# A change to a kernel

A Trainium2 kernel in raw Bass. Each change is traced through the code before it is run; then its result is given, and at the end why.

## The inputs

From the reference program:

~~~python
kernel_name = 'mk_adaln_ffn_d1_seqx_r4_5651e8'
_drawn_inputs = setup_inputs
def setup_inputs(seed: int=0):
    np.random.seed(seed)
    _w = jnp.asarray
    def _rec_inputs():
        import jax
        import jax.numpy as jnp
        _rk = jax.random.key(seed)
        x = 7.22e-05 + 1 * jax.random.normal(jax.random.fold_in(_rk, 1), (8, 512, 256), jnp.float32)
        _lenS = 512 - jax.random.randint(jax.random.fold_in(_rk, 7), (8,), 0, max(1, 512 // 4) + 1, jnp.int32)
        _lenS2 = 512 - jax.random.randint(jax.random.fold_in(_rk, 8), (8,), 0, max(1, 512 // 4) + 1, jnp.int32)
        cond_2048 = 0.997298 + 0.498944 * jax.random.normal(jax.random.fold_in(_rk, 11), (8, 512), jnp.float32)
        return (x, cond_2048)
    x, cond_2048 = _rec_inputs()
    def _L0_cond_setup():
        import jax, jax.numpy as jnp
        import numpy as np
        EPS_IN = 1e-05
        EPS_DM = 1e-08
        def _dcoef(weight, style):
            return jax.lax.rsqrt(jnp.einsum('oi,bi->bo', jnp.square(weight), jnp.square(style)) + EPS_DM)
        key = jax.random.key(seed)
        ks = jax.random.split(key, 7)
        B, S, H = (8, 256, 256)
        lim = 1.0 / np.sqrt(H)
        u = lambda k, shp: jax.random.uniform(k, shp, jnp.float32, -lim, lim)
        return {'x': jax.random.normal(ks[0], (B, S, H), jnp.float32), 'q_weight': u(ks[1], (H, H)), 'k_weight': u(ks[2], (H, H)), 'v_weight': u(ks[3], (H, H)), 'w_weight': u(ks[4], (H, H)), 'u_weight': u(ks[5], (H, H)), 'styles': jax.random.normal(ks[6], (B, 2 * H), jnp.float32) * 0.5 + 1.0, 'num_heads': 16}
    _L0_cond_all = _L0_cond_setup()
    _L0_cond_in = {k: v for k, v in _L0_cond_all.items() if k in ('q_weight', 'k_weight', 'v_weight', 'w_weight', 'u_weight')}
    del _L0_cond_all
    def _L0_ffn_setup():
        import jax, jax.numpy as jnp
        import numpy as np
        INT8_MAX = 127.0
        def _absmax_scale(x, axes):
            amax = jnp.max(jnp.abs(x), axis=axes, keepdims=True)
            return jnp.maximum(amax, 1e-12) / INT8_MAX
        key = jax.random.key(seed)
        k1, k2 = jax.random.split(key)
        lhs = jax.random.normal(k1, (4, 2048, 256), dtype=jnp.float32)
        rhs = jax.random.normal(k2, (256, 256), dtype=jnp.float32)
        return {'lhs': lhs, 'rhs': rhs}
    _L0_ffn_all = _L0_ffn_setup()
    _L0_ffn_in = {k: v for k, v in _L0_ffn_all.items() if k in ('rhs',)}
    del _L0_ffn_all
    return {'x': x, 'cond_2048': cond_2048, 'L0_cond_q_weight': _L0_cond_in['q_weight'], 'L0_cond_k_weight': _L0_cond_in['k_weight'], 'L0_cond_v_weight': _L0_cond_in['v_weight'], 'L0_cond_w_weight': _L0_cond_in['w_weight'], 'L0_cond_u_weight': _L0_cond_in['u_weight'], 'L0_ffn_rhs': _L0_ffn_in['rhs']}
def setup_inputs(seed=0):
    import zlib
    import numpy as np
    out = dict(_drawn_inputs(seed))
    spreads = {}
    factors = {}
    for name, (base, spread) in spreads.items():
        noise = np.random.default_rng([zlib.crc32(name.encode()), seed]).standard_normal(out[name].shape)
        drawn = base * np.exp(spread * noise) if base else spread * noise
        out[name] = jnp.asarray(drawn.astype(out[name].dtype))
    for name, factor in factors.items():
        out[name] = (out[name] * factor).astype(out[name].dtype)
    return out
~~~

## The kernel

This version passes the check below. Parts that the changes do not touch are left out, as marked.

~~~python
from contextlib import ExitStack
import concourse.bass as bass
from concourse import mybir
F32 = mybir.dt.float32
F32R = mybir.dt.float32r
BF16 = mybir.dt.bfloat16
I32 = mybir.dt.int32
ALU = mybir.AluOpType
ACT = mybir.ActivationFunctionType
AX = mybir.AxisListType
P = 128
INT8_MAX = 127.0
# ... lines 13 to 18 left out
WQ, WK, WV, WW, WU = range(5)
class Tally:
    def __init__(self):
        self.count = 0
# ... lines 23 to 29 stand in the diff
                [("q", a, 1), ("k", a, 1)],
                [("rhs", 0, 1), ("norms", a, 0)],
                [("fold", a, 0)],
                [("v", a, 0), ("rhs", 0, 2)]]
# ... lines 34 to 43 left out
    return [[("v", t, 1), ("v", t, 2)],
            [("v", t, 3), ("xt", a, 0), ("xt", a, 1)] + ([("yqt", y, 1)] if y >= 0 else []),
# ... lines 46 to 48 left out
            [("y", z, 1), ("norms", a, 0)],
            ffn[1] + [("fold", a, 0)],
            [("v", a, 0), ("yqt", z, 0)]]
def adaln_ffn_kernel(nc, x, cond, wq, wk, wv, ww, wu, rhs, out):
    B, S, H = x.shape
    NH, D = 16, H // 16
    KT = S // P
    HC = H // P
# ... lines 57 to 59 left out
    BIAS = NB * D
    ROWS = BIAS + 2
    HALF = P // 2
# ... lines 63 to 68 left out
    RING = 3
    NW = 3
    M_USES = NH * KT + 1
    STACK = 2 * 2 * NB * 16
# ... lines 73 to 81 stand in the diff
    USE = {key: n for n, key in enumerate(ORDER)}
    assert len(USE) == len(ORDER)
    zero_dram = nc.dram_tensor("zero_dram", (2, NP, S), F32).ap()
    rows_dram = nc.dram_tensor("rows_dram", (B, 3, H), F32).ap()
    ctx = ExitStack()
    with ctx:
        def sb(name, shape, dt=F32):
            return ctx.enter_context(nc.sbuf_tensor(name, shape, dt))
        def sem(name):
            return ctx.enter_context(nc.semaphore(name))
        ident = sb("ident", [P, P])
        ones = sb("ones", [P, P])
# ... lines 94 to 98 left out
        table = sb("table", [P, 1])
        first_batch = sb("first_batch", [B, P])
        qk_w = sb("qk_w", [P, 2, 2, HC, H], F32R)
        vs_w = sb("vs_w", [P, 2, HC, 2 * H], F32R)
# ... lines 103 to 114 left out
        rows = sb("rows", [P, 4, H])
# ... lines 116 to 122 left out
        norm_max = sb("norm_max", [P, 1])
        norm_row = sb("norm_row", [1, P])
# ... lines 125 to 154 left out
        demod_rows = o_n[:, :, :].rearrange("p k h -> p (k h)")[0:B, 0:3 * H].rearrange(
# ... lines 156 to 161 left out
        w_nat = [by_two[0][:, 0, :, :], by_two[0][:, 1, :, :], wv_nat[:, :, :], by_two[1][:, 0, :, :], by_two[1][:, 1, :, :]]
        rhs_nat = res[:, 0:HC, :]
        rhs_t = skip[:, 1, 0:HC, :]
        rhs_diag = skip[:, 1, HC, :].rearrange("p (c o) -> p c o", c=HC)
# ... lines 166 to 171 stand in the diff
        rhs_loaded, cond_loaded = sem("rhs_loaded"), sem("cond_loaded")
        first_x = [sem(f"first_x{i}") for i in range(2)]
        rows_stored, rows_loaded, style_loaded = sem("rows_stored"), sem("rows_loaded"), sem("style_loaded")
        x_loaded, res_loaded, pool_stored = sem("x_loaded"), sem("res_loaded"), sem("pool_stored")
        stack_loaded = [sem(f"stack_loaded{g}") for g in range(HC)]
        lane_loaded = [sem(f"lane_loaded{n}") for n in range(LANES)]
        shift_loaded = sem("shift_loaded")
        zero_loaded = [sem(f"zero_loaded{par}") for par in range(2)]
        pool_setup, const_ready = sem("pool_setup"), sem("const_ready")
        k_cleared = sem("k_cleared")
# ... lines 182 to 188 stand in the diff
        work_ready, work_freed = sem("work_ready"), sem("work_freed")
        wvs_ready, wd_ready = sem("wvs_ready"), sem("wd_ready")
        var_ready, rstd_ready, xn_ready, xt_ready = sem("var_ready"), sem("rstd_ready"), sem("xn_ready"), sem("xt_ready")
        hi_ready, low_ready, zero_stored = sem("hi_ready"), sem("low_ready"), sem("zero_stored")
        squares_ready, norms_summed, norms_ready = sem("squares_ready"), sem("norms_summed"), sem("norms_ready")
        flag_ready, fold_ready, v_ready = sem("flag_ready"), sem("fold_ready"), sem("v_ready")
        m_ready, m_freed = sem("m_ready"), sem("m_freed")
        shift_ready, last_stored = sem("shift_ready"), sem("last_stored")
        inverse_ready, demod_step = sem("inverse_ready"), sem("demod_step")
        st_ready, exp_done, pv_done, o_saved = sem("st_ready"), sem("exp_done"), sem("pv_done"), sem("o_saved")
        den_ready = sem("den_ready")
        o_normed, yq_ready, yqt_ready = sem("o_normed"), sem("yq_ready"), sem("yqt_ready")
        last_normed = sem("last_normed")
        res_ready, res_added = sem("res_ready"), sem("res_added")
        last_added, integers_t, product_t = sem("last_added"), sem("integers_t"), sem("product_t")
        dve_step = sem("dve_step")
        unit_ready, half_ready = sem("unit_ready"), sem("half_ready")
        spare = sem("spare")
# ... lines 207 to 214 left out
        def _(sp):
            def load_x(a):
                sp.dma_start(x_sb[:, :, :], x[a].rearrange("(k p) h -> p k h", p=P)).then_inc(x_loaded, 16)
                sp.dma_start(rows[:, 0, :], cond[a, 0:H].partition_broadcast(P)).then_inc(style_loaded, 16)
            def load_rows(a):
                sp.dma_start(rows[:, 1:4, :], rows_dram[a].partition_broadcast(P)).then_inc(rows_loaded, 16)
            def load_residual(z):
                sp.dma_start(x_res[:, :, :], x[z].rearrange("(k p) h -> p k h", p=P)).then_inc(res_loaded, 16)
            def wait(semaphore, value):
                sp.wait_ge(semaphore, value)
                sp.sem_inc(spare, 1)
# ... lines 226 to 230 left out
            def load_stack(a, n, part):
                g, is_k = n // 2, n % 2
                stack, which = (k_stack, K_PARTS) if is_k else (q_stack, Q_PARTS)
                wait((hi_ready, low_ready)[part], a * 4 + (n + 1))
                for j in range(NB):
                    if which[j] == part:
                        for e in range(2):
                            rows_of = slice(e * HALF + j * D, e * HALF + (j + 1) * D)
                            done = stack_loaded[g]
                            if a > 0:
                                done = lane_loaded[issued.count % LANES]
                                if issued.count >= LANES:
                                    wait(done, 16 * (issued.count // LANES))
                                issued.count += 1
                            sp.dma_start(stack[rows_of, a % 2, g * GP:(g + 1) * GP, :].bitcast(F32),
                                         parts[e * HALF:(e + 1) * HALF, n, part, :].bitcast(F32)).then_inc(done, 16)
            def load_shift(a):
                wait(flag_ready, a + 1)
                small = sp.value_load(flag[0:1, 0:1], min_val=0, max_val=1)
                with sp.If(small == 1):
                    sp.sem_inc(shift_loaded, SHIFT)
                with sp.Else():
# ... lines 253 to 255 left out
                    for j in range(2):
                        for e in range(2):
                            row = e * HALF + BIAS + j
                            sp.dma_start(q_stack[row:row + 1, a % 2, :, :].bitcast(F32),
                                         shift[e * NP:(e + 1) * NP, j, :].bitcast(F32)).then_inc(shift_loaded, 16)
                sp.nop()
            first = x[0].rearrange("(k p) h -> p k h", p=P)
            sp.dma_start(x_sb[:, 0:2, :], first[:, 0:2, :]).then_inc(first_x[0], 16)
            sp.dma_start(rows[:, 0, :], cond[0, 0:H].partition_broadcast(P)).then_inc(style_loaded, 16)
            sp.dma_start(x_sb[:, 2:4, :], first[:, 2:4, :]).then_inc(first_x[1], 16)
            sp.wait_ge(w_loaded[WK], 16)
            sp.wait_ge(first_x[0], 16)
            for m, w in ((WV, wv), (WW, ww), (WU, wu)):
                sp.dma_start(w_nat[m], w.rearrange("(c p) i -> p c i", p=P)).then_inc(w_loaded[m], 16)
            sp.dma_start(rhs_nat, rhs.rearrange("(c p) o -> p c o", p=P)).then_inc(rhs_loaded, 16)
            sp.wait_ge(xt_ready, 2)
            load_x(1)
            sp.wait_ge(q_cleared[0], 1)
            load_stack(0, 0, 0)
            load_stack(0, 0, 1)
            sp.wait_ge(k_cleared, 1)
# ... lines 277 to 285 stand in the diff
            sp.wait_ge(zero_stored, 16)
            for t in range(B):
                a, y = t + 1, t - 2
                if 2 <= a < B:
# ... lines 290 to 294 left out
                if a < B:
# ... lines 296 to 300 left out
                    if a + 1 < B:
                        wait(work_ready, USE[("xt", a, 1)] + 1)
                        load_x(a + 1)
                    for n in range(4):
                        for part in range(2):
                            load_stack(a, n, part)
# ... lines 307 to 310 left out
            for i in range(2):
                if i == 0:
                    sp.wait_ge(res_added, 2 * (B - 1) + 1)
                else:
                    sp.wait_ge(last_added, 1)
                sp.dma_start(out[B - 1, 2 * i * P:2 * (i + 1) * P, :].rearrange("(k p) h -> p k h", p=P),
                             res[:, 2 * i:2 * i + 2, :]).then_inc(last_stored, 16)
            sp.wait_ge(last_stored, 32)
            sp.wait_ge(pool_stored, 16 * (B - 1))
        @block.gpsimd
        def _(pool):
# ... lines 322 to 326 left out
            nc.gpsimd.memset(ones[:, :], 1.0).then_inc(const_ready, 1)
# ... lines 328 to 338 left out
            def inverse_root(a):
                pool.wait_ge(var_ready, a + 1)
                nc.gpsimd.tensor_tensor(rstd[:, :], var_eps[:, :], half[:, :].broadcast_to([P, KT]), ALU.pow
                                        ).then_inc(rstd_ready, 1)
# ... lines 343 to 365 left out
            def demodulate_output(b):
                if b == 0:
                    pool.wait_ge(first_rows, 1)
                else:
                    pool.wait_ge(rows_loaded, b * 16)
                for c in range(HC):
                    last = nc.gpsimd.tensor_tensor(w_demod[:, b % 2, c, :], ww_t[:, c, :], rows[:, 2, :], ALU.mult)
                last.then_inc(wd_ready, 1)
            def square(a, n):
                pool.wait_ge(hi_ready, a * 4 + (n + 1))
                nc.gpsimd.tensor_tensor(squares[:, n, :], parts[:, n, 0, :], parts[:, n, 0, :], ALU.mult
                                        ).then_inc(squares_ready, 1)
            def add_residual(z):
                pool.wait_ge(res_loaded, z * 16 + 16)
                for i in range(1 if z == B - 1 else 2):
                    two = slice(2 * i, 2 * i + 2)
# ... lines 382 to 384 left out
            def store(z):
                pool.wait_ge(res_added, z * 2 + 2)
                pool.sem_inc(spare, 1)
                nc.gpsimd.dma_start(out[z].rearrange("(k p) h -> p k h", p=P), res[:, :, :]).then_inc(pool_stored, 16)
            inverse_root(0)
            square(0, 0)
            square(0, 1)
# ... lines 392 to 400 stand in the diff
                if y >= 0:
                    pool.wait_ge(work_ready, USE[("y", y, 1)] + 1)
                demodulate_output(t)
                if a < B:
                    pool.wait_ge(fold_ready, a)
                    pool.sem_inc(spare, 1)
                    scale_values(a)
                    if a + 1 < B:
                        inverse_root(a + 1)
# ... lines 410 to 418 left out
        def _(act):
            act.dma_start(cond_nat, cond[:, :]).then_inc(cond_loaded, 16)
# ... lines 421 to 423 left out
            nc.scalar.activation(table[:, :], ones[:, 0:1], ACT.Sqrt)
# ... lines 425 to 428 left out
            def rounded(m, dst, done):
                nc.scalar.activation(dst, first_bank(m).rearrange("p (c o) -> p c o", c=HC), ACT.Copy).then_inc(done, 1)
# ... lines 431 to 433 left out
            def first_features(c):
                use = USE[("xt", 0, c)]
                act.wait_ge(work_ready, use + 1)
                nc.scalar.activation(x_t[:, 0, c, :], work[:, use % NW, :], ACT.Copy).then_inc(first_hi, 1)
# ... lines 438 to 450 left out
            def high_part(a, n):
# ... lines 452 to 456 left out
                else:
                    use = USE[("k" if n % 2 else "q", a, n // 2)]
                    bank = work[:, use % NW, :]
                    act.wait_ge(work_ready, use + 1)
                    wait_stack(act, a - 1, n // 2)
                scale = cols[:, a, n // 2:n // 2 + 1] if n % 2 == 0 else 1.0
                nc.scalar.activation(parts[:, n, 0, :], bank, ACT.Copy, scale=scale).then_inc(hi_ready, 1)
            def load_first_keys(n, j):
                for e in range(2):
                    rows_of = slice(e * HALF + j * D, e * HALF + (j + 1) * D)
                    act.dma_start(k_stack[rows_of, 0, n // 2 * GP:(n // 2 + 1) * GP, :].bitcast(F32),
                                  parts[e * HALF:(e + 1) * HALF, n, 0, :].bitcast(F32)).then_inc(stack_loaded[n // 2], 16)
            def exponentials(r):
                for u in (2 * r, 2 * r + 1):
# ... lines 471 to 474 left out
                    nc.scalar.activation(probs[:, r % RING, pair:pair + 2, :], scores[:, pair:pair + 2, :],
                                         ACT.Exp).then_inc(exp_done, 1)
            def save_first(pair):
# ... lines 478 to 480 left out
                nc.scalar.activation(o_raw[:, :], o_acc[:, :], ACT.Copy, scale=in_half[:, 0:1])
                nc.scalar.activation(den[:, :], o_acc[:, :], ACT.Copy, scale=in_half[:, 1:2]).then_inc(o_saved, 1)
            high_part(0, 0)
            high_part(0, 1)
            act.wait_ge(hi_ready, 2)
            act.wait_ge(k_cleared, 1)
            act.sem_inc(spare, 1)
            load_first_keys(1, 0)
            roots(slice(2 * HC, 5 * HC), 2)
# ... lines 490 to 504 stand in the diff
            for t in range(B):
                a = t + 1
                for i in range(SUPER):
# ... lines 508 to 518 left out
            for i in range(2):
                act.wait_ge(integers_t, i + 1)
                nc.scalar.activation(y_qt[:, :, 2 * i * P:2 * (i + 1) * P],
                                     scores[:, 2 + i, :].rearrange("p (c t) -> p c t", c=HC), ACT.Copy, bias=-MAGIC
                                     ).then_inc(yqt_ready, 1)
        @block.vector
        def _(dve):
            chain, taken = Tally(), Tally()
            def link(instruction):
                instruction.then_inc(dve_step, 1)
                chain.count += 1
                dve.wait_ge(dve_step, chain.count)
            def ready(*key):
                use = USE[key]
                assert use == taken.count, key
                taken.count += 1
                dve.wait_ge(work_ready, use + 1)
                return work[:, use % NW, :]
# ... lines 537 to 539 left out
            def modulate(a):
                dve.wait_ge(x_loaded, a * 16)
                dve.wait_ge(style_loaded, a * 16 + 16)
                link(nc.vector.tensor_tensor(x_sb[:, :, :], x_sb[:, :, :],
                                             rows[:, 0, :].unsqueeze(1).broadcast_to([P, KT, H]), ALU.mult))
            def measure():
                for k in range(KT):
                    last = nc.vector.bn_stats(stats[:, k, :], x_sb[:, k, :])
                link(last)
                dve.sem_inc(spare, 1)
                for k in range(KT):
                    last = nc.vector.bn_aggr(mv[:, k, :], stats[:, k, :])
                link(last)
                nc.vector.tensor_scalar(var_eps[:, :], mv[:, :, 1], EPS_NORM, None, ALU.add).then_inc(var_ready, 1)
            def normalise_x(a):
                dve.wait_ge(rstd_ready, a + 1)
                for k in range(KT):
                    last = nc.vector.tensor_scalar(x_sb[:, k, :], x_sb[:, k, :], mv[:, k, 0:1], rstd[:, k:k + 1],
                                                   ALU.subtract, ALU.mult)
                last.then_inc(xn_ready, 1)
            def features(a, c):
                split(x_t[:, 0, c, :], x_t[:, 1, c, :], ready("xt", a, c))
                dve.sem_inc(work_freed, 1)
                dve.sem_inc(xt_ready, 1)
            def low_part(a, n):
                g = n // 2
                bank = scores[:, n, :] if a == 0 else ready("k" if n % 2 else "q", a, g)
                dve.wait_ge(hi_ready, a * 4 + (n + 1))
                if n % 2:
                    nc.vector.tensor_tensor(parts[:, n, 1, :], bank, parts[:, n, 0, :], ALU.subtract
                                            ).then_inc(low_ready, 1)
                else:
                    nc.vector.scalar_tensor_tensor(parts[:, n, 1, :], bank, cols[:, a, g:g + 1],
                                                   parts[:, n, 0, :], ALU.mult, ALU.subtract
                                                   ).then_inc(low_ready, 1)
                if a > 0:
                    dve.wait_ge(low_ready, a * 4 + (n + 1))
                    dve.sem_inc(work_freed, 1)
            def skip_matrix(a):
                bank = ready("fold", a, 0).rearrange("p (c o) -> p c o", c=HC)
                split(vs_w[:, 0, :, H:2 * H], vs_w[:, 1, :, H:2 * H], bank)
                dve.sem_inc(work_freed, 1)
                dve.sem_inc(fold_ready, 1)
            def v_and_skip(b, k):
                both = ready("v", b, k)
                if k == 0 and b > 0:
                    dve.wait_ge(rows_loaded, b * 16)
                by_pair = "p (n j e d) -> p n j e d"
                for e in range(2):
                    nc.vector.tensor_tensor(
                        v_aug[:, k, :, e * D:(e + 1) * D].rearrange("p (n e j) d -> p n e j d", e=2, j=4)[:, :, e, :, :],
                        both[:, 0:H].rearrange(by_pair, e=2, j=4, d=D)[:, :, :, e, :],
                        rows[:, 1, :].rearrange(by_pair, e=2, j=4, d=D)[:, :, :, e, :], ALU.mult)
                nc.vector.tensor_tensor(skip[:, b % 2, k, :], both[:, H:2 * H], rows[:, 3, :], ALU.mult
                                        ).then_inc(v_ready, 1)
                dve.wait_ge(v_ready, b * KT + (k + 1))
# ... lines 596 to 606 stand in the diff
                link(nc.vector.tensor_reduce(bound[:, :], norm_prod[:, :, :], AX.XY, ALU.max))
                if a > 0:
                    dve.wait_ge(m_ready, a * M_USES)
                    dve.wait_ge(shift_loaded, a * SHIFT)
                nc.vector.tensor_scalar(flag[:, :], bound[:, :], SAFE_SCORE * SAFE_SCORE, None, ALU.is_le
                                        ).then_inc(flag_ready, 1)
            def row_shift(a):
                dve.wait_ge(flag_ready, a + 1)
                dve.sem_inc(spare, 1)
                small = dve.value_load(flag[0:1, 0:1], min_val=0, max_val=1)
                with dve.If(small == 1):
                    dve.sem_inc(m_freed, M_USES)
                with dve.Else():
                    for k in range(KT):
                        for h in range(NH):
                            n = k * NH + h
                            dve.wait_ge(m_ready, a * M_USES + (n + 1))
                            nc.vector.reduce_max(row_max[:, k, h:h + 1], work[:, n % NW, :], AX.X).then_inc(m_freed, 1)
                    dve.wait_ge(m_ready, a * M_USES + M_USES)
                    m_t = work[0:NH, 0, :]
                    nc.vector.tensor_scalar(shift[:, 0, :], m_t, -1.0, None, ALU.mult)
                    dve.drain()
                    nc.vector.scalar_tensor_tensor(shift[:, 1, :], m_t, -1.0, shift[:, 0, :], ALU.mult, ALU.subtract
                                                   ).then_inc(m_freed, 1)
                    dve.wait_ge(m_freed, a * M_USES + M_USES)
                    dve.sem_inc(spare, 1)
                dve.sem_inc(shift_ready, 1)
            def add_second(pair):
                dve.wait_ge(pv_done, KT * (2 * pair + 2))
                dve.wait_ge(o_saved, 2 * pair + 1)
                nc.vector.scalar_tensor_tensor(den[:, :], o_acc[:, :], in_half[:, 0:1], den[:, :], ALU.mult, ALU.add
# ... lines 638 to 660 left out
            def add_skip(z, i):
# ... lines 662 to 669 left out
                if z < B - 1:
                    dve.sem_inc(work_freed, 1)
# ... lines 672 to 691 left out
            def integers(z, i):
# ... lines 693 to 696 left out
                dve.sem_inc(work_freed, 1)
            def product(z, i):
# ... lines 699 to 711 left out
                if z < B - 1:
                    dve.sem_inc(work_freed, 1)
                dve.sem_inc(res_ready, 1)
            def right_features():
                link(nc.vector.tensor_copy(rhs_t[:, :, :], ready("rhs", 0, 0).rearrange("p (c k) -> p c k", c=HC)))
                dve.sem_inc(work_freed, 1)
# ... lines 718 to 728 left out
            def right_integers():
                nc.vector.tensor_scalar(rhs_q[:, :, :], ready("rhs", 0, 1).rearrange("p (c o) -> p c o", c=HC), MAGIC,
                                        None, ALU.subtract).then_inc(work_freed, 1)
            def right_scales():
                nc.vector.tensor_copy(rhs_scale_row[:, :], ready("rhs", 0, 2)[:, 0:H]).then_inc(work_freed, 1)
# ... lines 734 to 743 left out
            link(nc.vector.tensor_copy(cond_t[:, :, :], ready("cond", 0, 0)[:, 0:2 * HC * B].rearrange(
                "p (c b) -> p c b", b=B)))
            dve.sem_inc(work_freed, 1)
# ... lines 747 to 751 left out
            def sums(i, chunks):
# ... lines 753 to 756 left out
                dve.sem_inc(work_freed, 1)
# ... lines 758 to 760 left out
            for i in range(2):
                two = slice(2 * i, 2 * i + 2)
                dve.wait_ge(first_x[i], 16)
                link(nc.vector.tensor_tensor(x_sb[:, two, :], x_sb[:, two, :],
                                             rows[:, 0, :].unsqueeze(1).broadcast_to([P, 2, H]), ALU.mult))
# ... lines 766 to 772 left out
            sums(0, qk_chunks)
            rest(WQ, qk_w[:, 0, WQ, :, :], qk_w[:, 1, WQ, :, :], 1)
            normalise_x(0)
# ... lines 776 to 784 left out
            for c in range(HC):
                bank = ready("xt", 0, c)
                dve.wait_ge(first_hi, c + 1)
                link(nc.vector.tensor_tensor(x_t[:, 1, c, :], bank, x_t[:, 0, c, :], ALU.subtract))
                dve.sem_inc(work_freed, 1)
                dve.sem_inc(xt_ready, 1)
            rest(WK, qk_w[:, 0, WK, :, :], qk_w[:, 1, WK, :, :], 2)
            rest(WV, vs_w[:, 0, :, 0:H], vs_w[:, 1, :, 0:H], 3)
# ... lines 793 to 801 stand in the diff
                    nc.vector.tensor_tensor(squares[:, n, :], parts[:, n, 0, :], parts[:, n, 0, :], ALU.mult
# ... lines 803 to 836 stand in the diff
                    invert(2 * z + 1)
                    v_and_skip(t, 2)
                    normalise(2 * z + 1)
                v_and_skip(t, 3)
                if t == B - 1:
# ... lines 842 to 855 left out
                    taken.count += 2
# ... lines 857 to 861 left out
                if a + 1 < B:
                    modulate(a + 1)
                    measure()
# ... lines 865 to 909 left out
        def _(pe):
            def transpose(dst, src, rows=P):
                return nc.tensor.transpose(dst, src, ident[0:rows, 0:rows])
            def claim(*key):
                use = USE[key]
                if use >= NW:
                    pe.wait_ge(work_freed, use - NW + 1)
                return work[:, use % NW, :]
# ... lines 918 to 944 left out
            def x_transposed(a, c):
# ... lines 946 to 950 left out
                last.then_inc(work_ready, 1)
            def projected(kind, a, g):
# ... lines 953 to 961 left out
                else:
                    bank, done = claim(kind, a, g), work_ready
# ... lines 964 to 968 left out
            def skip_matrix(a):
                pe.wait_ge(wvs_ready, a + 1)
                if a == 0:
                    pe.wait_ge(wu_ready, 1)
                bank = claim("fold", a, 0)
                for hc in range(HC):
                    for c in range(HC):
                        last = nc.tensor.matmul(bank[:, hc * H:(hc + 1) * H], wv_scaled[:, c, hc * P:(hc + 1) * P],
                                                wu_t[:, c, :], start=(c == 0), stop=(c == HC - 1))
                last.then_inc(work_ready, 1)
            def values(b, k):
                if k == 0:
                    pe.wait_ge(fold_ready, b + 1)
                bank = claim("v", b, k)
                operands = [(x_t[:, i, c, k * P:(k + 1) * P], vs_w[:, j, c, :])
                            for c in range(HC) for i, j in PART_PRODUCTS]
                for n, (lhs, right) in enumerate(operands):
                    last = nc.tensor.matmul(bank, lhs, right, start=(n == 0), stop=(n == len(operands) - 1))
# ... lines 987 to 1001 stand in the diff
                small = pe.value_load(flag[0:1, 0:1], min_val=0, max_val=1)
                with pe.If(small == 1):
                    pe.sem_inc(m_ready, M_USES)
                with pe.Else():
                    pe.wait_ge(work_freed, uses_done)
                    for g in range(HC):
                        wait_stack(pe, a, g)
                    for k in range(KT):
                        for h in range(NH):
                            n = k * NH + h
                            if n >= NW:
                                pe.wait_ge(m_freed, a * M_USES + (n - NW + 1))
                            rows_of = slice(h // NP * HALF, h // NP * HALF + BIAS)
                            nc.tensor.matmul(work[:, n % NW, :], q_stack[rows_of, a % 2, h % NP, k * P:(k + 1) * P],
                                             k_stack[rows_of, a % 2, h % NP, :], start=True, stop=True
                                             ).then_inc(m_ready, 1)
                    pe.wait_ge(m_freed, a * M_USES + (M_USES - 1))
                    for k in range(KT):
                        last = transpose(work[0:NH, 0, k * P:(k + 1) * P], row_max[:, k, :])
                    last.then_inc(m_ready, 1)
                    pe.wait_ge(m_freed, a * M_USES + M_USES)
                    pe.wait_ge(shift_loaded, a * SHIFT + SHIFT)
                pe.nop()
# ... lines 1025 to 1030 left out
            def output(z, i):
# ... lines 1032 to 1040 left out
                last.then_inc(work_ready, 1)
            def last_output(z, i, c):
# ... lines 1043 to 1053 left out
                last.then_inc(work_ready if c == 0 else product_t, 1)
            def quantised_transposed(z, i):
# ... lines 1056 to 1058 left out
                else:
# ... lines 1060 to 1066 left out
                    last.then_inc(work_ready, 1)
            def int_product(z, i):
# ... lines 1069 to 1071 left out
                else:
                    bank, done = claim("ffn", z, i), work_ready
                for k in range(2):
                    tok = slice((2 * i + k) * P, (2 * i + k + 1) * P)
# ... lines 1076 to 1079 left out
            def right_features():
                pe.wait_ge(rhs_loaded, 16)
                bank = claim("rhs", 0, 0)
# ... lines 1083 to 1086 left out
                last.then_inc(work_ready, 1)
            def right_integers():
                pe.wait_ge(rhs_ready, 1)
                bank = claim("rhs", 0, 1)
# ... lines 1091 to 1094 left out
                last.then_inc(work_ready, 1)
            def right_scales():
                bank = claim("rhs", 0, 2)
                for c in range(HC):
                    last = nc.tensor.matmul(bank[:, c * P:(c + 1) * P], ones[:, :], rhs_diag[:, c, :],
                                            start=True, stop=True)
                last.then_inc(work_ready, 1)
            def fill(t, i):
# ... lines 1103 to 1112 stand in the diff
                    if not last:
                        x_transposed(a, 0)
                        x_transposed(a, 1)
                    if y >= 0:
                        quantised_transposed(y, 1)
                elif i == 2:
                    if first:
# ... lines 1120 to 1138 left out
                elif i == 5:
                    if last:
                        quantised_transposed(z, 1)
                    else:
                        if first:
# ... lines 1144 to 1146 left out
                        norms_transposed(a)
                elif i == 6:
# ... lines 1149 to 1151 left out
                    else:
                        if y >= 0:
                            int_product(y, 1)
                        skip_matrix(a)
                else:
# ... lines 1157 to 1159 left out
                    else:
                        values(a, 0)
                        row_maxima(a, USE[("v", a, 0)] + 1)
                        if first:
                            right_scales()
# ... lines 1165 to 1171 stand in the diff
                bank = claim("row", 0, 1)
                nc.tensor.matmul(bank[:, 0:H], first_batch[:, :], demod_rows[:, 2, :],
                                 start=True, stop=True).then_inc(work_ready, 1)
            def keep_clock(bank, n):
                for _ in range(n):
                    nc.tensor.matmul(bank[:, 0:P], ones[:, :], ident[:, :], start=True, stop=True)
            pe.wait_ge(const_ready, 2)
            keep_clock(work[:, NW - 1, :], 8)
            pe.wait_ge(cond_loaded, 16)
            bank = claim("cond", 0, 0)
            for c in range(2 * HC):
                last = transpose(bank[:, c * B:(c + 1) * B], cond_nat[:, c * P:(c + 1) * P], rows=B)
            last.then_inc(work_ready, 1)
            keep_clock(work[:, NW - 1, :], 8)
# ... lines 1186 to 1206 left out
            bank = claim("sums", 0, 0)
            summed(bank, WQ, 0)
            summed(bank, WK, 1).then_inc(work_ready, 1)
# ... lines 1210 to 1214 left out
            bank = claim("sums", 0, 1)
            keep_clock(bank, 6)
            projected("q", 0, 0)
            projected("k", 0, 0)
            summed(bank, WV, 0)
            summed(bank, WW, 1)
# ... lines 1221 to 1231 stand in the diff
                for i, m in enumerate(ms):
# ... lines 1233 to 1243 stand in the diff
                    if i == 5 and t < B - 1:
                        norms(t + 1)
                    scores_of(r + 1)
                    fill(t, i)
            values_of(B * ROUNDS - 2)
            values_of(B * ROUNDS - 1)
            def keep_busy(n):
                for _ in range(n):
                    nc.tensor.matmul(o_acc[:, 0:P], ones[:, :], ident[:, :], start=True, stop=True)
            z = B - 1
            keep_clock(scores[:, 0, :], 12)
# ... lines 1255 to 1280 left out
~~~

## The check

Each version is built for the chip and then run in the instruction-level simulator with its race detector on. The run must end, and the outputs must be finite and agree with the reference within bounds. A version can fail by a data race, a semaphore race, a deadlock, NaN or inf, wrong values, a read of memory that it has not written, or a refusal by the build. The simulator fills memory that was never written with NaN and refuses most reads of bytes that still belong to an earlier tile. The race detector takes semaphore waits and drains, with what follows from them, as order. Queue order serves between TensorE's matmuls and transposes, except in the row-tile case below; on another engine it does not order a compute instruction's write after an earlier compute instruction's read, whatever the distance. It also counts as data races, when nothing orders them, two engines on one PSUM bank and 32-partition quadrant, reads included; two matmuls from different row tiles of one tiling mode into one bank and quadrant; and two Pool instructions in which different Q7 cores both read or both write the same 16 partitions, the cores being counted from each operand's start partition. A wait on an engine's compute instruction covers its earlier compute instructions. Most reads of SBUF or PSUM bytes last written under another tensor's name are refused, padding included.

## Change 1, to the kernel above

~~~diff
--- before.py
+++ after.py
@@ -23,7 +23,7 @@
 def step_fills(t, last):
     a, z, y = t + 1, t - 1, t - 2
     if t == 0:
-        return [[("row", 0, 0), ("row", 0, 1), ("v", t, 0), ("v", t, 1), ("v", t, 2)],
+        return [[("v", t, 0), ("v", t, 1), ("v", t, 2)],
                 [("v", t, 3), ("xt", a, 0), ("xt", a, 1)],
                 [("rhs", 0, 0)],
                 [("q", a, 0), ("k", a, 0)],
@@ -73,9 +73,8 @@
     SHIFT = 2 * 2 * 16
     LANES = 4
     LANE_HALF = 2 * 2 * NB // LANES
-    ORDER = [("cond", 0, 0), ("sums", 0, 0), ("xt", 0, 0), ("xt", 0, 1), ("sums", 0, 1), ("norms", 0, 0), ("fold", 0, 0),
-             ("rows", 0, 0), ("rows", 0, 1)]
-    PROLOGUE_USES = len(ORDER)
+    ORDER = [("cond", 0, 0), ("sums", 0, 0), ("xt", 0, 0), ("xt", 0, 1), ("sums", 0, 1), ("rows", 0, 0),
+             ("rows", 0, 1), ("fold", 0, 0), ("row", 0, 0), ("row", 0, 1)]
     for t in range(B):
         for fill in step_fills(t, B - 1):
             ORDER += fill
@@ -166,6 +165,8 @@
         scores = ctx.enter_context(nc.psum_tensor("scores", [P, 4, S], F32))
         o_acc = ctx.enter_context(nc.psum_tensor("o_acc", [P, S], F32))
         work = ctx.enter_context(nc.psum_tensor("work", [P, NW, S], F32))
+        def norms_bank(a):
+            return o_acc[:, :] if a == 0 else work[:, USE[("norms", a, 0)] % NW, :]
         def first_bank(m):
             return scores[:, m, :] if m < 4 else o_acc[:, :]
         w_loaded = [sem(f"w_loaded{m}") for m in range(5)]
@@ -182,7 +183,7 @@
         q_cleared = [sem(f"q_cleared{par}") for par in range(2)]
         demod_summed, root_ready, demod_ready = sem("demod_summed"), sem("root_ready"), sem("demod_ready")
         weight_ready, w_sq_ready, rhs_ready = sem("weight_ready"), sem("w_sq_ready"), sem("rhs_ready")
-        first_rows = sem("first_rows")
+        first_rows, first_norms = sem("first_rows"), sem("first_norms")
         cond_ready, split_hi, split_done = sem("cond_ready"), sem("split_hi"), sem("split_done")
         first_ready, first_hi, wu_ready, ww_ready = sem("first_ready"), sem("first_hi"), sem("wu_ready"), sem("ww_ready")
         cols_ready, demod_rows_ready = sem("cols_ready"), sem("demod_rows_ready")
@@ -277,9 +278,10 @@
             load_stack(0, 1, 1)
             load_stack(0, 2, 0)
             load_stack(0, 2, 1)
+            load_stack(0, 3, 0)
             load_stack(0, 3, 1)
             load_shift(0)
-            sp.wait_ge(demod_rows_ready, 1)
+            sp.wait_ge(demod_rows_ready, 2)
             sp.dma_start(rows_dram[:, :, :], demod_rows[:, :, :]).then_inc(rows_stored, 16)
             sp.wait_ge(q_cleared[1], 1)
             sp.wait_ge(k_cleared, 2)
@@ -392,9 +394,9 @@
             demodulation()
             pool.wait_ge(w_loaded[WV], 16)
             scale_values(0)
+            inverse_root(1)
             nc.gpsimd.memset(k_stack[:, 1, :, :].bitcast(F32), 1.0).then_inc(k_cleared, 1)
             nc.gpsimd.memset(q_stack[:, 1, :, :].bitcast(F32), 0.0).then_inc(q_cleared[1], 1)
-            inverse_root(1)
             pool.wait_ge(ww_ready, 1)
             for t in range(B):
                 a, y = t + 1, t - 2
@@ -490,15 +492,19 @@
             load_first_keys(1, 2)
             high_part(0, 2)
             high_part(0, 3)
-            act.wait_ge(hi_ready, 4)
-            act.sem_inc(spare, 1)
-            load_first_keys(3, 0)
-            load_first_keys(3, 2)
-            nc.scalar.activation(table[:, :], ones[:, 0:1], ACT.Exp)
+            for n in range(2):
+                use = USE[("rows", 0, n)]
+                act.wait_ge(work_ready, use + 1)
+                ms = slice(0, 2) if n == 0 else slice(2, 3)
+                nc.scalar.activation(demod_rows[:, ms, :], work[0:B, use % NW, 0:(2 - n) * H].rearrange(
+                    "b (m o) -> b m o", m=2 - n), ACT.Copy).then_inc(demod_rows_ready, 1)
+                act.wait_ge(demod_rows_ready, n + 1)
+                act.sem_inc(work_freed, 1)
             use = USE[("fold", 0, 0)]
             act.wait_ge(work_ready, use + 1)
             nc.scalar.activation(vs_w[:, 0, :, H:2 * H], work[:, use % NW, :].rearrange("p (c o) -> p c o", c=HC), ACT.Copy
                                  ).then_inc(first_hi, 1)
+            nc.scalar.activation(table[:, :], ones[:, 0:1], ACT.Exp)
             act.wait_ge(zero_stored, 16)
             act.wait_ge(half_ready, 1)
             act.sem_inc(spare, 1)
@@ -596,11 +602,14 @@
                 dve.sem_inc(work_freed, 1)
             def largest_norms(a):
                 dve.wait_ge(norms_summed, a + 1)
-                nc.vector.reduce_max(norm_max[:, :], work[:, USE[("norms", a, 0)] % NW, :], AX.X
-                                     ).then_inc(norms_ready, 1)
+                nc.vector.reduce_max(norm_max[:, :], norms_bank(a), AX.X).then_inc(norms_ready, 1)
             def bound_flag(a):
-                link(nc.vector.tensor_copy(norm_row[:, :], ready("norms", a, 0)[0:1, 0:P]))
-                dve.sem_inc(work_freed, 1)
+                if a == 0:
+                    dve.wait_ge(first_norms, 1)
+                    link(nc.vector.tensor_copy(norm_row[:, :], norms_bank(a)[0:1, 0:P]))
+                else:
+                    link(nc.vector.tensor_copy(norm_row[:, :], ready("norms", a, 0)[0:1, 0:P]))
+                    dve.sem_inc(work_freed, 1)
                 by_group = norm_row[:, :].rearrange("o (g w) -> o g w", g=HC)
                 link(nc.vector.tensor_tensor(norm_prod[:, :, :], by_group[:, :, 0:HG], by_group[:, :, 32:32 + HG],
                                              ALU.mult))
@@ -793,9 +802,11 @@
             dve.wait_ge(cols_ready, 1)
             low_part(0, 0)
             low_part(0, 1)
+            modulate(1)
             sums(1, other_chunks)
             dve.wait_ge(root_ready, 2)
             nc.vector.reciprocal(demod[:, other_chunks, :], demod[:, other_chunks, :]).then_inc(inverse_ready, 1)
+            measure()
             with nc.allow_low_precision("only for the bound of the scores"):
                 for n in (2, 3):
                     dve.wait_ge(hi_ready, n + 1)
@@ -803,34 +814,27 @@
                                             ).then_inc(squares_ready, 1)
             low_part(0, 2)
             low_part(0, 3)
+            taken.count += 2
             largest_norms(0)
-            bound_flag(0)
             bank = ready("fold", 0, 0).rearrange("p (c o) -> p c o", c=HC)
             dve.wait_ge(first_hi, HC + 1)
             link(nc.vector.tensor_tensor(vs_w[:, 1, :, H:2 * H], bank, vs_w[:, 0, :, H:2 * H], ALU.subtract))
             dve.sem_inc(work_freed, 1)
             dve.sem_inc(fold_ready, 1)
-            link(nc.vector.tensor_copy(demod_rows[:, 0:2, :],
-                                       ready("rows", 0, 0)[0:B, :].rearrange("b (m o) -> b m o", m=2)))
-            dve.sem_inc(work_freed, 1)
-            link(nc.vector.tensor_copy(demod_rows[:, 2, :], ready("rows", 0, 1)[0:B, 0:H]))
-            dve.sem_inc(work_freed, 1)
-            dve.sem_inc(demod_rows_ready, 1)
-            row_shift(0)
-            modulate(1)
-            measure()
+            bound_flag(0)
             link(nc.vector.tensor_copy(rows[:, 1:3, :], ready("row", 0, 0).rearrange("p (m o) -> p m o", m=2)))
             dve.sem_inc(work_freed, 1)
             link(nc.vector.tensor_copy(rows[:, 3, :], ready("row", 0, 1)[:, 0:H]))
             dve.sem_inc(work_freed, 1)
             dve.sem_inc(first_rows, 1)
+            v_and_skip(0, 0)
+            row_shift(0)
             for t in range(B):
                 a, z, y = t + 1, t - 1, t - 2
                 if t == 0:
-                    v_and_skip(t, 0)
                     v_and_skip(t, 1)
+                    normalise_x(1)
                     v_and_skip(t, 2)
-                    normalise_x(1)
                 else:
                     add_second(2 * z + 1)
                     v_and_skip(t, 1)
@@ -987,15 +991,14 @@
                 last.then_inc(work_ready, 1)
             def norms(a):
                 pe.wait_ge(squares_ready, a * 4 + 4)
-                bank = claim("norms", a, 0)
+                bank = norms_bank(0) if a == 0 else claim("norms", a, 0)
                 for n in range(4):
                     last = nc.tensor.matmul(bank[32 * n:32 * (n + 1), :], head_ones[:, :], squares[:, n, :],
                                             start=True, stop=True)
                 last.then_inc(norms_summed, 1)
             def norms_transposed(a):
                 pe.wait_ge(norms_ready, a + 1)
-                bank = work[:, USE[("norms", a, 0)] % NW, :]
-                transpose(bank[0:1, 0:P], norm_max[:, :]).then_inc(work_ready, 1)
+                transpose(norms_bank(a)[0:1, 0:P], norm_max[:, :]).then_inc(first_norms if a == 0 else work_ready, 1)
             def row_maxima(a, uses_done):
                 pe.wait_ge(flag_ready, a + 1)
                 pe.sem_inc(spare, 1)
@@ -1103,10 +1106,8 @@
                 a, z, y = t + 1, t - 1, t - 2
                 first, last = t == 0, t == B - 1
                 if i == 0:
-                    if first:
-                        rows_of_first()
-                        values(t, 0)
-                    values(t, 1)
+                    if not first:
+                        values(t, 1)
                     values(t, 2)
                 elif i == 1:
                     values(t, 3)
@@ -1165,7 +1166,7 @@
                         else:
                             quantised_transposed(z, 0)
             def rows_of_first():
-                pe.wait_ge(demod_rows_ready, 1)
+                pe.wait_ge(demod_rows_ready, 2)
                 bank = claim("row", 0, 0)
                 nc.tensor.matmul(bank[:, :], first_batch[:, :], demod_rows[:, 0:2, :].rearrange("b m o -> b (m o)"),
                                  start=True, stop=True).then_inc(work_ready, 1)
@@ -1221,11 +1222,6 @@
             summed(bank, WU, 2).then_inc(work_ready, 1)
             projected("q", 0, 1)
             projected("k", 0, 1)
-            pe.wait_ge(work_freed, USE[("norms", 0, 0)] - NW + 1)
-            keep_clock(work[:, USE[("norms", 0, 0)] % NW, :], 6)
-            norms(0)
-            norms_transposed(0)
-            skip_matrix(0)
             pe.wait_ge(demod_ready, 1)
             for n, ms in enumerate(((WV, WW), (WU,))):
                 bank = claim("rows", 0, n)
@@ -1233,11 +1229,18 @@
                     for g in range(HC):
                         last = transpose(bank[0:B, i * H + g * P:i * H + (g + 1) * P], demod[:, m * HC + g, :])
                 last.then_inc(work_ready, 1)
-            row_maxima(0, PROLOGUE_USES)
+            skip_matrix(0)
+            norms(0)
+            rows_of_first()
+            norms_transposed(0)
+            values(0, 0)
+            row_maxima(0, USE[("v", 0, 0)] + 1)
             for t in range(B):
                 for i in range(SUPER):
                     r = t * ROUNDS + 2 * i
                     scores_of(r)
+                    if r == 0:
+                        values(0, 1)
                     if r > 0:
                         values_of(r - 2)
                         values_of(r - 1)
~~~

### Trace

1. The hunks in order.
 - `step_fills`: the t == 0 first fill loses the two "row" uses.
 - `ORDER`: drops ("norms",0,0), puts "rows" before "fold", appends the two "row" uses; `PROLOGUE_USES` goes.
 - `norms_bank(a)`: `o_acc` for a == 0. New semaphore `first_norms`.
 - SP: adds `load_stack(0, 3, 0)`; its `demod_rows_ready` wait becomes 2.
 - Pool: `inverse_root(1)` moves before the two memsets.
 - ACT: drops `load_first_keys(3, 0)` and `(3, 2)`; copies the "rows" banks into `demod_rows`; the Exp table load moves later.
 - DVE: `modulate(1)`, `measure()`, `bound_flag(0)`, `v_and_skip(0, 0)`, `row_shift(0)` and `normalise_x(1)` move; `taken.count += 2` is added.
 - PE: norms go to `o_acc`; rows, skip_matrix, norms, rows_of_first, norms_transposed, values(0,0), row_maxima become the new prologue; values(0,1) goes after `scores_of(0)`.

2. Slot numbering with NW = 3. cond 0, sums 1, xt 2 and 3, sums 4, rows 5 and 6, fold 7, row 8 and 9, v(0,0) 10, v(0,1) 11, v(0,2) 12, v(0,3) 13. PE claims in order: rows 5, 6, fold 7, row 8, 9, v 10, 11, then 12 in fill(0,0). This agrees with ORDER. DVE takes: sums 4, `taken.count += 2` to 7, fold 7, row 8, 9, v 10, then 11, 12, 13. The asserts in `ready` hold. Does len(USE) equal len(ORDER)? "norms" 0 vanishes, and "row" keys occur once.

3. Claims wait on `work_freed` counts. rows 5 needs 3 frees, rows 6 needs 4, fold 7 needs 5, row 8 needs 6, row 9 needs 7, v 10 needs 8, v 11 needs 9, v 12 needs 10. The frees must follow use order although two engines increment. Frees 0 to 4 come from DVE (use 4 through `sums(1, ...)`). Frees 5 and 6 are ACT; 7 is DVE. Can the order mix? DVE's free of 7 follows `first_hi >= HC + 1`, which ACT raises in its fold copy, after its own `act.sem_inc(work_freed, 1)` twice on the same queue. Can ACT's free of 5 come before DVE's free of 4? PE's rows transposes wait `demod_ready`, which follows the demodulation that needs `inverse_ready` from the reciprocal after `sums(1, ...)`, and the free inside sums comes before that reciprocal on DVE. So ACT's increments follow DVE's fifth free through `demod_ready`, provided Pool's `demodulation()` (left out) waits `inverse_ready`; the rows transposes read WV, WW and WU of demod, so it must. PE's rows 6 claim waits 4 frees, and use 4's free precedes as well. Only one increment is possible at each count.

4. ACT's rows copy: `demod_rows[:, ms, :]` is over `o_n`, 8 partitions; the PSUM input `work[0:B, use % NW, 0:(2-n)*H]` has 512 columns, then 256, with m = 2 then 1. `act.wait_ge(demod_rows_ready, n + 1)` then gives completion before `sem_inc(work_freed)`. SP and `rows_of_first` wait 2. The first readers are thus covered. Is the demod_rows region free of an earlier user? It was written by DVE before in the same prologue phase, and `o_n` is not used by attention until later; PE's first `scores_of` comes after the rows matmuls. Its SP read into `rows_dram` existed before as well.

5. Bank conflicts in `work`. rows 5 is bank 2, rows 6 bank 0, fold bank 1, row 8 bank 2, row 9 bank 0, v(0,0) bank 1, v(0,1) bank 2. fold bank 1 was used by use 4, freed at count 5: `claim` waits 5. Row 8 waits 6, ACT's read of 5 being complete. Row 9 waits 7. v(0,0) waits 8, given by DVE after fold. ACT's read of fold precedes DVE's through `first_hi`. DVE's fold subtract is linked before the free.

6. `o_acc` as norms bank. Earlier use: `first_bank(4)`, WU, and `save_first`'s later o_acc. WU prepared as `first_bank(4)` = `o_acc[:, :]` by PE in the prologue, read by ACT or DVE (`rounded`, `wu_ready`). Norms(0) writes `o_acc` after `skip_matrix(0)`, which does `pe.wait_ge(wu_ready, 1)` for a == 0. The ACT copy and any DVE `rest` of WU in o_acc must be complete. `wu_ready` counts whatever finishes wu_t; `wu_t` is read as a whole operand by skip_matrix, so the copy is done. If WU's bank is also read by another engine for squares, `summed(bank, WU, 2)` uses some squared weights; PE already waited for those. So o_acc is covered unless an unseen reader remains.

7. norms(0) to transpose: `squares_ready` 4, four column-tile matmuls into partitions 32n; all row tile the same. Then `norms_summed` 1, DVE `reduce_max(norms_bank(0))` waits it, raising `norms_ready`; PE's transpose waits `norms_ready` 1; it writes `o_acc[0:1, 0:P]` and raises `first_norms`; DVE waits. Next writer of o_acc: `values_of(0)` at r = 1 (t=0, i=1), which depends on exponentials. Does anything order DVE's `norm_row` copy before it? The copy is linked, then bound_flag raises `flag_ready`; PE's `row_maxima(0)` waits `flag_ready` 1 before the loop. Closed.

8. DVE and PE circular waits. DVE: largest_norms(0) waits norms; fold waits ACT; PE has issued fold before norms. ACT's fold copy waits PE. bound_flag(0) waits `first_norms`: PE does `rows_of_first` first, claiming row 8 (6 frees, ACT's) and row 9 (7, ACT's). Then transpose waits `norms_ready`. Then values(0,0) waits `fold_ready` 1 and claim 10 (8 frees, DVE fold). It then does not need row frees. `row_maxima(0, 11)` waits `flag_ready` first; on the small branch it passes. v(0,1) claim 11 waits 9 frees: DVE's row 8. Good. SP `load_shift(0)` waits `flag_ready`, then `demod_rows_ready`: it precedes no dependency of the flag.

9. row_maxima large branch: `uses_done` 11 requires work_freed 11, meaning v(0,0) freed, by `v_and_skip(0, 0)` placed before `row_shift(0)`. Good. `row_shift` in that branch is closed by that.

10. Does `v_and_skip(0,0)` before `row_shift(0)` need anything unavailable? It reads `rows` 1 and 3, written by the linked row copies. `demodulate_output(0)` waits `first_rows` 1. Row 1:4 reload by SP waits later; unchanged.

11. `load_first_keys(3, ...)` on ACT removed; `load_stack(0, 3, 0)` on SP added. Does the count agree? `K_PARTS` positions with part 0 appear as j = 0 and 2 by `load_first_keys(n, 0)` and `(n, 2)`, each two DMAs on `stack_loaded[n // 2]` = `stack_loaded[1]`. load_stack with a = 0 issues for j with which[j] == 0 the same two e's on `stack_loaded[g]`, g = 1. Total the same if K_PARTS has 0 at just 0 and 2; steady state loads n = 3 part 0 with load_stack. It waits `hi_ready >= 4`, and `k_cleared` was waited by SP earlier.

12. Pool: `inverse_root(1)` waits `var_ready` 2 before the memsets. `var_ready` 2 comes from DVE `measure()`, after `modulate(1)`, `sums(1)`, `root_ready` 2, and the reciprocal. Pool has done `demodulation()` and `scale_values(0)` by then. modulate(1) waits `x_loaded` 16 and `style_loaded` 32, from SP's `load_x(1)` after `xt_ready` 2. SP queues it before the stack loads. `load_x(1)` overwrites x_sb after xt_ready and rows[:,0]; DVE's modulate precedes. Deadlock? DVE's `modulate(1)` before `sums(1)` depends only on `xt_ready`, raised earlier on DVE. No cycle.

13. rstd overwrite: `inverse_root(1)` writes `rstd` after `var_ready` 2, which DVE raises after `normalise_x(0)`, read on DVE. Is the read of rstd complete? `xn_ready` from normalise_x's last, PE transposed after it, `load_x(1)` followed; modulate waited. A read of `var_eps` by Pool before `measure()` writes it again: DVE waited `rstd_ready` 1. `stats` and `mv` written by the second measure: mv reads in normalise_x(0) finished through xn_ready, PE, `xt`, and `x_loaded`. Closed.

14. normalise_x(1) now between v_and_skip(0,1) and (0,2): needs `rstd_ready` 2 from Pool early. It writes x_sb, modulated and linked. `xn_ready` then feeds PE xt in fill(0,1), after values(0,3); v 12 needs 10 frees, v 13 needs 11 frees: all before. xt 14 needs 12 frees: v 11.

15. x_t overwrite: features(1, c) writes x_t while values(0,3) reads; `ready("xt",1,c)` follows PE's transposes queued after values(0,3), and work_ready's completion covers earlier matmuls. Closed.

16. The Exp table load reads `ones` and writes `table`, as before, after Sqrt's write on ACT; the new spot is later, with many waits since.

17. `work_ready` on ACT: use 5 wait 6, use 6 wait 7, fold wait 8. PE's work_ready increments: norms' transpose no longer adds to it, matching the removed use. Exact.

18. `scores` banks: low_part(0, n) reads `scores[:, n, :]`; PE's `scores_of(0)` writes scores. PE passed `flag_ready` and `wait_stack`, after DVE's low_part(0,3). ACT's high_part reads precede `hi_ready`. values(0,1) after scores_of(0) claims 11, waiting 9 frees; DVE's row copies do not depend on PE beyond row 8 and 9 and norms_transposed(0), which PE issues before values(0,1). Fine.

19. Forecast: nothing found. Riskiest access is norms(0) into `o_acc`, closed on entry by `wu_ready` and on exit by `flag_ready`; the remainder is in unprinted WU reads. The likeliest residual fault is a race there. The version is expected to pass.

Verdict before the run: it passes the check (chance of passing: 72 in 100).

### Result

The version passed the check.

## Why change 1 passed

A near version failed with a data race:

~~~text
PsumBankConflict: PSUM bank conflict (core 0): DVE READ(scores) and the earlier Activation READ(scores) both use PSUM bank 3, partitions 0-31, and nothing orders them: the earlier instruction is Activation instruction #34 and engine DVE is only synchronized with Activation instructions through #29.
Prior Instruction I-1311 : ACT Activation wait:S[st_ready]>=2 out=[dt.float32@probs_set+1024:[[6144, 128], [1, 1024]]] in=[dt.float32@scores_set+1024:[[2048, 128], [1, 1024]], 0, 1, 0] func=ActivationFunctionType.Exp  update:S[exp_done]++1
[cut]
~~~

From that version to this one (the hunks that bear on the fault; 4 others are left out):

~~~diff
--- before.py
+++ after.py
@@ -808,11 +813,7 @@
                     nc.vector.tensor_tensor(squares[:, n, :], parts[:, n, 0, :], parts[:, n, 0, :], ALU.mult
                                             ).then_inc(squares_ready, 1)
-            link(nc.vector.tensor_copy(demod_rows[:, 0:2, :],
-                                       ready("rows", 0, 0)[0:B, :].rearrange("b (m o) -> b m o", m=2)))
-            dve.sem_inc(work_freed, 1)
-            link(nc.vector.tensor_copy(demod_rows[:, 2, :], ready("rows", 0, 1)[0:B, 0:H]))
-            dve.sem_inc(work_freed, 1)
-            dve.sem_inc(demod_rows_ready, 1)
             low_part(0, 2)
+            low_part(0, 3)
+            taken.count += 2
             largest_norms(0)
             bank = ready("fold", 0, 0).rearrange("p (c o) -> p c o", c=HC)
@@ -828,5 +829,4 @@
             dve.sem_inc(first_rows, 1)
             v_and_skip(0, 0)
-            low_part(0, 3)
             row_shift(0)
             for t in range(B):
~~~

The place most easily broken is PSUM bank 3. DVE's `low_part(0, 3)` reads `scores[:, 3, :]`, and the first rounds then reuse `scores`: PE writes it and ACT's `exponentials` reads it. Here `low_part(0, 3)` stands before `largest_norms(0)` and `bound_flag(0)`. The `flag_ready` increment therefore follows that read on DVE, and PE's `row_maxima(0, ...)` does `pe.wait_ge(flag_ready, a + 1)` before `scores_of(0)`. ACT's Exp waits `st_ready`, so it comes later still.

The near version puts `low_part(0, 3)` after `v_and_skip(0, 0)`, behind the flag. PE is then released with DVE's read still outstanding. The message shows DVE READ(scores) against Activation I-1311, an Exp waiting `st_ready>=2` over 1024 columns from offset 1024, which is banks 2 and 3. The DVE instruction is not named; `low_part(0, 3)` is the likely one.

The deciding rule is in the message and in the check: two engines on one bank and quadrant, reads included, need an order. The Trainium skill's PSUM page measures read against read as `PSUM_COLLISION` too. A likely worse effect, not run separately, is that the near version subtracts `parts` from scores already written there.

On a chip. No chip run of this version is shown, and a pass in the simulator leaves that open.

The trace in hindsight. Step 18 decided it: "PE passed `flag_ready`", after `low_part(0,3)`. Its added "`wait_stack`" rests on left-out lines; the near run suggests that the first scores do not wait for the low part of n = 3, so that wait does not protect here, and the flag does.

Step 7 is false in "at r = 1 (t=0, i=1)": with r = `t * ROUNDS + 2 * i`, i = 1 gives r = 2, where `values_of(0)` runs. Its finding stands.

Step 6 (who reads `o_acc` for WU), step 3 (waits inside `demodulation()`) and step 11 (`K_PARTS`) rested on unprinted lines or inference. The pass settles those doubts for the simulator.

To carry over. When a DVE read of a shared PSUM bank is moved relative to the semaphore increment that releases the bank's next users, check that the read is still issued before that increment, that the increment is on a compute instruction or comes behind a wait or an explicit drain that covers the read, and that the next writer waits for it.
